# A change to a kernel

A Trainium2 kernel in raw Bass. Each change is traced through the code before it is run; then its result is given, and at the end why.

## The inputs

From the reference program:

~~~python
kernel_name = 'mk_metaformer_d2_conv_nhwc512_r4_d45907'
~~~

The reference program's inputs, by name, type and shape:

~~~text
x: float32 [8, 24, 24, 128]
L0_conv_wq_w: float32 [16, 128]
L0_conv_wq_b: float32 [16]
L0_conv_wk_w: float32 [16, 128]
L0_conv_wk_b: float32 [16]
L0_conv_wv_w: float32 [16, 128]
L0_conv_wv_b: float32 [16]
L0_conv_out_w: float32 [128, 16]
L0_conv_out_b: float32 [128]
L0_conv_w_bias_table: float32 [24, 24]
L0_ffn_router: float32 [128, 8]
L0_ffn_shared_gate: float32 [128, 64]
L0_ffn_shared_up: float32 [128, 64]
L0_ffn_shared_down: float32 [64, 128]
L0_ffn_W_gate: float32 [8, 128, 64]
L0_ffn_W_up: float32 [8, 128, 64]
L0_ffn_W_down: float32 [8, 64, 128]
L1_conv_Wq: float32 [128, 16]
L1_conv_Wk: float32 [128, 16]
L1_conv_Wv: float32 [128, 128]
L1_conv_gamma: float32 [1]
L1_ffn_switch_w: float32 [16, 128]
L1_ffn_switch_b: float32 [16]
L1_ffn_expert_w: float32 [16, 128, 128]
L1_ffn_expert_b: float32 [16, 128]
~~~

## The kernel

This version passes the check below. Parts that the changes do not touch are left out, as marked.

~~~python
from contextlib import ExitStack
import concourse.bass as bass
from concourse import mybir
F32 = mybir.dt.float32
F32R = mybir.dt.float32r
BF16 = mybir.dt.bfloat16
I32 = mybir.dt.int32
ALU = mybir.AluOpType
ACT = mybir.ActivationFunctionType
AX = mybir.AxisListType
B, S, C = 8, 24, 128
SS = S * S
N = B * SS
P = 128
NT = N // P
HID = 16
# ... lines 17 to 20 left out
E1 = 16
CAP = int(1.2 * N / E1)
SR = P
SLOTS = E1 * 3 * SR
GT = 9
CH = 3 * P
HALF = SS // 2
NB_SS = -(-SS // P)
EPS_C, EPS_T = 1e-6, 1e-5
K_ID, K_TRI, K_ONE, K_DIAG, K_SEL, K_SGN, K_PRI, K_EB = 0, 128, 256, 384, 480, 992, 994, 1026
# ... lines 31 to 35 left out
    def did(self, ins):
        ins.then_inc(self.sem, 1)
        self.n += 1
    def wait(self):
        self.eng.wait_ge(self.sem, self.base + self.n)
# ... lines 41 to 46 left out
def metaformer_kernel(nc, A, out):
    ctx = ExitStack()
    with ctx:
        def sb(name, shape, dt=F32):
            return ctx.enter_context(nc.sbuf_tensor(name, shape, dt))
# ... lines 52 to 57 left out
        def late_sem(name):
            return ctx.enter_context(nc.semaphore(name))
        def late_sems(name, n=2):
            return [late_sem(f"{name}{j}") for j in range(n)]
        R = sb("R", [P, NT, C])
        konst = sb("konst", [P, K_COLS])
        ident = konst[:, K_ID:K_ID + P]
        xn = [sb(f"xn{p}", [P, GT, C]) for p in range(2)]
        NG = NT // GT
# ... lines 67 to 70 left out
        xTf = [sb(f"xTf{p}", [P, CH]) for p in range(2)]
        wide0 = sb("wide0", [P, 2 * NB_SS * NB_SS * P])
# ... lines 73 to 75 left out
        psum = [ctx.enter_context(nc.psum_tensor(f"ps{j}", [P, 1024], F32)) for j in range(4)]
        bank = [psum[j // 2][:, (j % 2) * 512:(j % 2) * 512 + 512] for j in range(8)]
        slots = nc.dram_tensor("slots", [2 * SLOTS + N, C], F32, kind="Internal").ap()
        def norm_stats(d, src, n, p, rows, eps, var_ok, mean=0.5):
            for t in range(n):
                ins = nc.vector.bn_stats(st[p][:rows, t, :], src[:, t, :])
            norm_moments(d, ins, n, p, rows, eps, var_ok, mean)
        def norm_moments(d, ins, n, p, rows, eps, var_ok, mean=0.5):
# ... lines 84 to 96 left out
            nc.vector.tensor_scalar(m[:rows, 5, :n], m[:rows, 3, :n], 1.0 / C, eps,
                                    ALU.mult, ALU.add).then_inc(var_ok, 1)
# ... lines 99 to 102 left out
        def norm_apply(src, n, p, rows, xn_ok):
            for t in range(n):
                ins = nc.vector.tensor_scalar(xn[p][:rows, t, :], src[:, t, :], sm[p][:rows, 4, t:t + 1],
                                              rstd[p][:rows, t:t + 1], ALU.subtract, ALU.mult)
            ins.then_inc(xn_ok, 1)
        wkvq = sb("wkvq", [C, 3 * HID])
        bkvq = sb("bkvq", [G96, T96 * 3 * HID])
        wo = sb("wo", [33, C])
        tabT = sb("tabT", [G96, S])
        Wmix = sb("Wmix", [G96, G96])
        wcol = 2 * NB2 * P - P
        wstage = sb("wstage", [C, wcol + 2 * C])
        gu_w = [sb(f"gu_w{h}", [C, wcol + 2 * C], F32R) for h in range(2)]
        wd = sb("wd", [P, NB2, C])
        sel = sb("sel", [P, E2 // 2 * P], F32R)
        rt2 = sb("rt2", [C, E2])
        rt1 = sb("rt1", [C, E1])
        rb1 = sb("rb1", [P, E1])
# ... lines 121 to 126 stand in the diff
        local = ExitStack()
        ctx.callback(local.close)
        def lsb(name, shape, dt=F32):
            return local.enter_context(nc.sbuf_tensor(name, shape, dt))
        kvq = lsb("kvq", [G96, B, T96, 3 * HID])
        stage1 = ExitStack()
        ctx.callback(stage1.close)
        xall = stage1.enter_context(nc.sbuf_tensor("xall", [G96, B * T96, C], F32))
        nmr_odd = stage1.enter_context(nc.sbuf_tensor("nmr_odd", [G96, T96], F32))
        xaT = [wide0[:, p * SS:(p + 1) * SS] for p in range(2)]
        def image(i, p):
            return bass.ds(T96 * (2 * i + p), T96)
        xa_in, xn_ok, xaT_ps, xaT_ok = sems("xa_in"), sems("xn_ok"), sems("xaT_ps"), sems("xaT_ok")
# ... lines 140 to 146 stand in the diff
                for b in range(B):
                    if b >= 2:
                        sp.wait_ge(xa_in[b % 2], 16 * (b // 2))
                    sp.dma_start(xall[:, T96 * b:T96 * (b + 1), :],
                                 A["x"][b].rearrange("(t r) w c -> (r w) t c", r=4)).then_inc(xa_in[b % 2], 16)
                    if b == 1:
                        sp.dma_start(ident, A["konst"][:, K_ID:K_ID + P]).then_inc(ld, 16)
                        sp.dma_start(wkvq[:], A["wkvq"]).then_inc(ld, 16)
                        sp.dma_start(bkvq[:], A["bkvq"].to_broadcast([G96, T96 * 3 * HID])).then_inc(ld, 16)
                sp.dma_start(konst[:, K_ID + P:], A["konst"][:, K_ID + P:]).then_inc(ld2, 16)
                sp.dma_start(R[:], A["x"].rearrange("b h w c -> (b h w) c").rearrange(
                    "(t p) c -> p t c", p=P)).then_inc(ld2, 16)
                for k in range(4):
                    sp.dma_start(tabT[k * S:(k + 1) * S, :], A["tabT"]).then_inc(ld2, 16)
                sp.wait_ge(wo0, 1)
                sp.dma_start(wo[0:HID, :], A["woT"]).then_inc(ld2, 16)
                sp.dma_start(wo[32:33, :], A["ob"].rearrange("(o c) -> o c", o=1)).then_inc(ld2, 16)
                sp.dma_start(wstage[:], A["wstage"]).then_inc(ld2, 16)
                sp.dma_start(wd[:, 0:NB2 - 1, :], A["wd"].rearrange("(k p) c -> p k c", p=P)).then_inc(ld2, 16)
                sp.dma_start(wd[0:H2, NB2 - 1, :], A["wd_s"]).then_inc(ld2, 16)
                sp.dma_start(rt2[:], A["rt2"]).then_inc(ld2, 16)
                sp.dma_start(rt1[:], A["rt1"]).then_inc(ld2, 16)
                sp.dma_start(rb1[:], A["rb1"].rearrange("(o e) -> o e", o=1).to_broadcast([P, E1])).then_inc(ld2, 16)
# ... lines 170 to 175 stand in the diff
                nc.gpsimd.memset(wo[:], 0.0).then_inc(wo0, 1)
                nc.gpsimd.memset(neg_half[:], -0.5).then_inc(msk, 1)
                pool.wait_ge(msk, 1)
                with pool.Fori(0, B // 2) as i:
                    for p in range(2):
                        pool.wait_ge(var_ok[p], i + 1)
                        norm_rstd(T96, p, G96, rstd_ok[p])
                    pool.wait_ge(rstd_ok[1], 2 * i + 1)
                    nc.gpsimd.tensor_tensor(nmr_odd[:], sm[1][:G96, 4, :T96], rstd[1][:G96, :T96],
                                            ALU.mult).then_inc(rstd_ok[1], 1)
            @block.vector
            def _(dve):
                d = Steps(dve, dve1)
                def add_bias(i):
                    dve.wait_ge(ld, 16 * LOADS1)
                    for p in range(2):
                        dve.wait_ge(kvq_ps[p], i + 1)
                        nc.vector.tensor_tensor(kvq[:, 2 * i + p],
                                                bank[4 + p][:G96, :T96 * 3 * HID].rearrange("p (t d) -> p t d", t=T96),
                                                bkvq[:].rearrange("p (t d) -> p t d", t=T96),
                                                ALU.add).then_inc(kvq_ok[p], 1)
# ... lines 197 to 214 left out
            def _(pe):
                def trip(i, first=False):
                    for p in range(2):
# ... lines 218 to 220 left out
                        for t in range(T96):
                            last = nc.tensor.transpose(
# ... lines 223 to 225 left out
                    for p in range(2):
# ... lines 227 to 230 left out
                        for t in range(T96):
                            last = nc.tensor.matmul(o[:G96, t * 3 * HID:(t + 1) * 3 * HID],
# ... lines 233 to 240 left out
            def _(act):
                def trip(i, first=False):
                    act.wait_ge(rstd_ok[1], 2 * i + 2)
                    if not first:
                        act.wait_ge(xaT_ps[1], i)
                    for t in range(T96):
                        ins = nc.scalar.activation(xn[1][:G96, t, :], xall[:, image(i, 1), :][:, t, :], ACT.Identity,
                                                   bias=nmr_odd[:, t:t + 1], scale=rstd[1][:G96, t:t + 1])
                    ins.then_inc(xn_ok[1], 1)
                    for p in range(2):
                        act.wait_ge(xaT_ps[p], i + 1)
                        if not first:
                            act.wait_ge(kvq_ps[p], i)
                        nc.scalar.activation(xaT[p].rearrange("c (h n) -> c h n", h=2),
                                             psum[p][:].rearrange("c (h n) -> c h n", h=2)[:, :, :HALF],
                                             ACT.Copy).then_inc(xaT_ok[p], 1)
                trip(0, first=True)
                with act.Fori(1, B // 2) as i:
                    trip(i)
        stage1.close()
        TD = T96 * HID
# ... lines 262 to 271 left out
        TOK = (6, 7, 0, 1)
# ... lines 273 to 324 left out
            def _(act):
                nc.scalar.activation(tabT[:], tabT[:], ACT.Exp).then_inc(tab, 1)
                nc.scalar.activation(btd(eq), kv4[:, :, :, 2, :], ACT.Exp, scale=-1.0).then_inc(eqs, 1)
                act.wait_ge(ksub, 1)
                nc.scalar.activation(ek[:], ek[:], ACT.Exp).then_inc(eks, 1)
                for h in range(2):
                    act.wait_ge(mix_ps, h + 1)
                    nc.scalar.activation(mt[:, 2 * h], bank[3 * h + 2][:TD, :CH], ACT.Copy).then_inc(qTs, 1)
                nc.scalar.activation(gu_w[0][:], wstage[:], ACT.Copy).then_inc(split_h, 1)
                for g in range(2):
                    act.wait_ge(nm3, g + 1)
                    for t in range(GT):
                        ins = nc.scalar.activation(xn[g][:, t, :], R[:, GT * g + t, :], ACT.Identity,
                                                   bias=nmr3[g][:, t:t + 1], scale=rstd[g][:, t:t + 1])
                        if t % 3 == 2:
                            ins.then_inc(xn3[g], 1)
            @block.gpsimd
            def _(pool):
                nc.gpsimd.memset(ytok[:], 1.0).then_inc(ones2, 1)
                for g in range(NG):
                    pool.wait_ge(var3, g + 1)
                    norm_rstd(GT, g, P, rs3)
                    if g < 2:
                        pool.wait_ge(rs3, g + 1)
                        nc.gpsimd.tensor_tensor(nmr3[g][:], sm[g][:, 4, :], rstd[g][:], ALU.mult).then_inc(nm3, 1)
            @block.sync
            def _(sp):
                sp.wait_ge(ones2, 1)
                for h in range(2):
                    sp.wait_ge(y_ok, h + 1)
                    for t in range(T96):
                        to = ytok[0:HID, :].rearrange("d (b t n) -> d b t n", b=B, t=T96)
                        sp.dma_start(to[:, 4 * h:4 * h + 4, t, :],
                                     y[h][t * HID:(t + 1) * HID, :].rearrange("d (b n) -> d b n", b=4)
                                     ).then_inc(y_in[h], 16)
# ... lines 360 to 386 left out
        V = [sb(f"V{p}", [P, NB_SS, C + 1]) for p in range(2)]
        Q = [sb(f"Q{p}", [97, NB_SS * P], F32R) for p in range(3)]
        K = [sb(f"K{p}", [97, NB_SS * P], F32R) for p in range(3)]
# ... lines 390 to 395 left out
        local = ExitStack()
# ... lines 397 to 403 left out
        CB = [0, 1, 4, 5, 6, 7]
        TB = 4
# ... lines 406 to 449 left out
            def _(pool):
                nc.gpsimd.memset(wd[H2:P, NB2 - 1, :], 0.0).then_inc(wz3, 1)
                pool.wait_ge(wz3, 1)
                nc.gpsimd.memset(cT[:].bitcast(F32), 0.0).then_inc(cz3, 1)
# ... lines 454 to 490 left out
            def _(act):
                for i in range(TRIPS3):
                    for u in range(6):
                        q, n = u % 2, 3 * i + u // 2
                        act.wait_ge(tr3, 6 * i + u + 1)
                        if n:
                            act.wait_ge(lm3[q], n)
                        nc.scalar.activation(xTf[q][:], bank[CB[u]][:, :CH], ACT.Copy)
                        nc.scalar.activation(xTH[:, slice(CH * (6 * i + u), CH * (6 * i + u + 1))], bank[CB[u]][:, :CH],
                                             ACT.Copy).then_inc(xt3, 1)
                act.wait_ge(sl3, 1)
                nc.scalar.activation(ex8[0], d8[0], ACT.Exp).then_inc(ex3, 1)
                nc.scalar.activation(sel[:], konst[:, K_SEL:K_SEL + E2 * H2], ACT.Copy)
# ... lines 504 to 529 left out
            def _(dve):
                d = Steps(dve, dve3b)
                d.n = TOP2_STEPS
                choose(d, 1)
                weigh(d, 1)
                for b in range(NT // TB):
                    dve.wait_ge(cH3, b + 1)
                    at = slice(b * TB * P, (b + 1) * TB * P)
                    nc.vector.tensor_tensor(cT[32:32 + E2, at], bank[b % 8][:E2, :], cT[0:E2, at].bitcast(F32),
                                            ALU.subtract).then_inc(cL3, 1)
            @block.scalar
            def _(act):
                def high_weights(first, end):
                    for b in range(first, end):
                        act.wait_ge(cps3, b + 1)
                        nc.scalar.activation(cT[0:E2, b * TB * P:(b + 1) * TB * P], bank[b % 8][:E2, :],
                                             ACT.Copy).then_inc(cH3, 1)
                act.wait_ge(cz3, 1)
                high_weights(0, EARLY)
                act.wait_ge(sl3, 2)
                nc.scalar.activation(ex8[1], d8[1], ACT.Exp).then_inc(ex3, 1)
                high_weights(EARLY, NT // TB)
            @block.tensor
            def _(pe):
                for b in range(NT // TB):
                    if b == EARLY:
                        pe.wait_ge(spl3, 2)
                    if b >= 8:
                        pe.wait_ge(cL3, b - 7)
                    for t in range(TB):
                        last = nc.tensor.transpose(bank[b % 8][:E2, t * P:(t + 1) * P], weights[:, b * TB + t, :], ident)
                    last.then_inc(cps3, 1)
# ... lines 562 to 578 left out
        with nc.Block() as block:
            @block.gpsimd
            def _(pool):
                nc.gpsimd.memset(zrow[:], 0.0).then_inc(z4, 1)
                z = Steps(pool, k0)
                firsts = [(K[q][:], 0.0) for q in range(3)] + [(Q[q][64:97, :], 0.0) for q in range(3)]
                firsts += [(Q[q][r:r + 1, :], -1.0) for q in range(3) for r in (64, 96)]
                firsts += [(Q[q][:, SS:], 0.0) for q in range(3)]
                firsts += [(V[p][64:P, NB_SS - 1, :C], 0.0) for p in range(2)]
                firsts += [(V[p][:, :, C:C + 1], 1.0) for p in range(2)] + [(carry[:], 0.0)]
                firsts += [(mx[p][:], 0.0) for p in range(2)] + [(nomax[:], 0.0)]
                firsts += [(pt_tiles[p][64:P, NB_SS - 1, :], 0.0) for p in range(2)]
                firsts += [(pt_tiles[0][:, :, SS:], 0.0), (pt_tiles[1][:, :, :P - SS % P], 0.0)]
                for ap, value in firsts:
                    z.did(nc.gpsimd.memset(ap.bitcast(F32), value))
                    z.wait()
                for g in range(BEFORE):
                    pool.wait_ge(var5, g + 1)
                    norm_rstd(GT, g, P, rs5)
            @block.sync
            def _(sp):
                sp.wait_ge(z4, 1)
                for k in range(SLOTS // (SR * 12)):
                    sp.dma_start(slots[k * SR * 12:(k + 1) * SR * 12, :].rearrange("(p t) c -> p t c", t=12),
                                 zrow[:SR]).then_inc(zf4, 16)
                for k in range(NT // 12):
                    first = SLOTS + k * P * 12
                    sp.dma_start(slots[first:first + P * 12, :].rearrange("(p t) c -> p t c", t=12),
                                 zrow[:]).then_inc(zf4, 16)
                sp.wait_ge(zf4, 16 * ZFILLS)
# ... lines 609 to 694 left out
            def _(dve):
# ... lines 696 to 725 left out
                def ahead(u):
                    if u < 6:
                        g = u // 3
                        for t in range(3 * (u % 3), 3 * (u % 3) + 3):
                            ins = nc.vector.bn_stats(st[g][:, t, :], R[:, GT * g + t, :])
                        if u % 3 == 2:
                            norm_moments(f, ins, GT, g, P, EPS_C, var5)
                    elif u < 9:
                        if u == 6:
                            dve.wait_ge(rs5, 1)
                        for t in range(3 * (u - 6), 3 * (u - 6) + 3):
                            ins = nc.vector.tensor_scalar(xn[0][:, t, :], R[:, t, :], sm[0][:, 4, t:t + 1],
# ... lines 738 to 749 left out
        GN = GT * P
        JB = [(k * P, min(P, SS - k * P)) for k in range(NB_SS)]
        PT = pt_tiles
        PT_AT = [0, P - SS % P]
# ... lines 754 to 756 left out
        gidx = sb("gidx", [P, NT], I32)
        prob = sb("prob", [P, NT])
        local = ExitStack()
# ... lines 760 to 766 left out
        oh = [lsb(f"oh{p}", [P, GT, E1], BF16) for p in range(2)]
        lg = [lsb(f"lg{p}", [P, GT, E1]) for p in range(2)]
        lx = [lsb(f"lx{p}", [P, GT, E1]) for p in range(2)]
        w1 = [lsb(f"w1_{p}", [P, GT, E1]) for p in range(2)]
        cm = [lsb(f"cm{p}", [P, 8, GT]) for p in range(2)]
        sidx = [lsb(f"sidx{p}", [P, GT], I32) for p in range(2)]
        var6, rs6, xn6, t_ps, t_hi, t_lo, qk_ps, sh_ok, st_ok, qk_in = (
            late_sem(n) for n in "var6 rs6 xn6 t_ps t_hi t_lo qk_ps sh_ok st_ok qk_in".split())
        qk_in = [qk_in, late_sem("qk_in1")]
        no_max = late_sem("no_max")
        v_ps, v_ok, e_ps, mx_ok, mT, mH, mL, et_ps, pt_ok, pv, o_ok, k6 = (
            late_sem(n) for n in "v_ps v_ok e_ps mx_ok mT mH mL et_ps pt_ok pv o_ok k6".split())
        l_tr, l_xt, l_ps, lg_ok, d6, ex6, oh6, cnt6, cr6, sx6, rr5, r6 = (
# ... lines 780 to 785 stand in the diff
            g, odd = n // 2, n % 2
            if not odd:
                return [(k * P, m, GT * g + k, 0) for k, (_, m) in enumerate(JB)]
            return [(0, P // 2, GT * g + NB_SS - 1, P // 2)] + [
                ((k + 1) * P, P, GT * g + NB_SS + k, 0) for k in range(NB_SS - 1)]
        def tiles(g):
            return slice(GT * g, GT * (g + 1))
        def ahead(n):
            g, chunks = ((n + 3) // 2, (0, 1)) if n % 2 else ((n + 2) // 2, (2,))
            return (g, chunks) if 0 <= g < NG else (None, ())
        def behind(n, lag):
            g = (n - lag) // 2
            return g if (n - lag) % 2 == 0 and 0 <= g < NG else None
        def xn_buffer(g):
# ... lines 800 to 805 stand in the diff
            return c.unsqueeze(2).to_broadcast([P, GT, E1])
        with nc.Block() as block:
            @block.gpsimd
            def _(pool):
                for g in range(BEFORE, NG):
# ... lines 811 to 816 left out
                    for t in range(GT):
                        ins = nc.gpsimd.tensor_scalar(xn[p][:, t, :], R[:, GT * g + t, :], sm[p][:, 4, t:t + 1],
                                                      rstd[p][:, t:t + 1], ALU.subtract, ALU.mult)
                    ins.then_inc(xn5, 1)
                def scatter(g, ts):
                    if ts[0] == 0:
                        pool.wait_ge(sx6, g + 1)
                    for t in ts:
                        nc.gpsimd.indirect_dma_start(
                            slots, bass.IndirectOffsetOnAxis(sidx[g % 2][:, t:t + 1], 0),
                            xn_buffer(g)[:, t, :], None).then_inc(sc6[g % 2], 16)
                def rstd6(g):
# ... lines 829 to 834 left out
                    nc.gpsimd.tensor_tensor(nmr[p][:], sm[p][:, 4, :], rstd[p][:], ALU.mult).then_inc(rs6, 1)
                rstd6(0)
                rstd6(1)
                scatter(0, range(GT))
                rstd6(2)
                scatter(1, range(0, SPLIT))
# ... lines 841 to 849 stand in the diff
                    sp.sem_clear(done)
                for n in range(B):
                    q = n % 3
                    sp.wait_ge(st_ok, n + 1)
                    if n >= 3:
                        sp.wait_ge(et_ps, NB_SS * (n - 2))
                    sp.dma_start(Q[q][0:64, :SS].bitcast(F32), sQK[n % 2][0:64, :].bitcast(F32)).then_inc(qk_in[n % 2], 16)
                    sp.dma_start(K[q][0:64, :SS].bitcast(F32), sQK[n % 2][64:128, :].bitcast(F32)).then_inc(
# ... lines 858 to 863 stand in the diff
                o_step = Steps(dve, rr5)
                r = Steps(dve, r6)
                def apply5(g):
                    p = g % 2
                    dve.wait_ge(rs5, g + 1)
                    norm_apply(R[:, tiles(g), :], GT, p, P, xn5)
                def maximum(n, k):
                    m = JB[k][1]
                    dve.wait_ge(e_ps, NB_SS * n + k + 1)
# ... lines 873 to 876 left out
                def stack(n):
# ... lines 878 to 880 left out
                    nc.vector.scalar_tensor_tensor(
                        sQK[n % 2][:].rearrange("r (h n) -> r h n", h=2), halves(psum[2]), konst[:, K_SGN + 1:K_SGN + 2],
                        sH[n % 2][:].bitcast(F32).rearrange("r (h n) -> r h n", h=2),
                        ALU.mult, ALU.subtract).then_inc(st_ok, 1)
# ... lines 885 to 888 left out
                def attended(n, ks):
                    blocks = i_blocks(n)
                    dve.wait_ge(pv, NB_SS * n + ks[-1] + 1)
                    for k in ks:
                        _, m, _, lo = blocks[k]
                        at = k % 3 * (C + 1) + C
# ... lines 895 to 897 left out
                    for k in ks:
                        _, m, tile, lo = blocks[k]
                        o = bank[6 + k // 3][lo:lo + m, k % 3 * (C + 1):k % 3 * (C + 1) + C]
                        at = R[lo:lo + m, tile, :]
                        nc.vector.scalar_tensor_tensor(at, o, rs[n % 2][lo:lo + m, k:k + 1], at,
                                                       ALU.mult, ALU.add).then_inc(o_ok, 1)
                def low_halves(n):
                    g, chunks = ahead(n)
                    for c in chunks:
                        dve.wait_ge(t_hi, 3 * g + c + 1)
                        at = slice(g * GN + c * CH, g * GN + (c + 1) * CH)
# ... lines 909 to 934 left out
                def route_slot(g):
# ... lines 936 to 941 left out
                    r.wait()
                    r.did(nc.vector.tensor_reduce(c[:, 2], w1[p][:], AX.X, ALU.add))
                def place_counts(g):
# ... lines 945 to 950 left out
                    nc.vector.tensor_tensor(carry[:, 1 - p], bank[4][:, GT * E1:(GT + 1) * E1], carry[:, p],
                                            ALU.add).then_inc(cr6, 1)
                def place_sums(g):
                    p = g % 2
                    c = cm[p]
                    r.wait()
                    r.did(nc.vector.tensor_tensor(w1[p][:], lg[p][:], oh[p][:], ALU.mult))
                    dve.wait_ge(ex6, g + 1)
                    r.did(nc.vector.tensor_reduce(c[:, 3], lx[p][:], AX.X, ALU.add))
                    r.wait()
                    r.did(nc.vector.tensor_reduce(c[:, 4], w1[p][:], AX.X, ALU.add))
                    r.did(nc.vector.reciprocal(prob[:, tiles(g)], c[:, 3]))
                def place_index(g):
                    p = g % 2
# ... lines 965 to 970 stand in the diff
                    r.did(nc.vector.tensor_tensor(c[:, 6], c[:, 6], trash, ALU.subtract))
                    r.wait()
                    r.did(nc.vector.tensor_tensor(c[:, 6], c[:, 6], c[:, 5], ALU.mult))
                    r.wait()
                    r.did(nc.vector.tensor_tensor(c[:, 6], c[:, 6], trash, ALU.add))
                    r.wait()
                    if g >= 2:
                        dve.wait_ge(sc6[p], 16 * GT * (g // 2))
                    nc.vector.tensor_copy(sidx[p][:], c[:, 6]).then_inc(sx6, 1)
                    r.did(nc.vector.scalar_tensor_tensor(gidx[:, tiles(g)], c[:, 5], float(SLOTS + N), c[:, 6],
# ... lines 981 to 985 left out
                for n in range(-2, LAST):
                    stats = n + 2 if n in (0, 1) else behind(n, 3)
                    for k in range(NB_SS):
# ... lines 989 to 992 left out
                        if stats is not None and k < 3:
# ... lines 994 to 1001 left out
                            for t in range(3 * k, 3 * k + 3):
                                ins = nc.vector.bn_stats(st[stats % 2][:, t, :], R[:, GT * stats + t, :])
# ... lines 1004 to 1018 left out
                    if 0 <= n + 1 < B:
                        low_row(n + 1)
                    if behind(n, 6) is not None:
                        place_sums(behind(n, 6))
                        place_index(behind(n, 6))
                    if behind(n, 5) is not None:
                        add_bias(behind(n, 5), 2)
                    if n > -2:
# ... lines 1027 to 1032 stand in the diff
                    g, chunks = ahead(n)
                    for c in chunks:
                        act.wait_ge(t_ps, 3 * g + c + 1)
                        nc.scalar.activation(hT[:, g * GN + c * CH:g * GN + (c + 1) * CH], bank[4 + c % 2][:, :CH],
                                             ACT.Copy).then_inc(t_hi, 1)
# ... lines 1038 to 1045 stand in the diff
                        if 0 <= n < B:
                            m = JB[k][1]
                            act.wait_ge(et_ps, NB_SS * n + k + 1)
                            if k == 0 and n >= 2:
                                act.wait_ge(pv, NB_SS * (n - 1))
                            at = slice(PT_AT[n % 2], PT_AT[n % 2] + SS)
                            nc.scalar.activation(PT[n % 2][:m, k, at].rearrange("j (h n) -> j h n", h=2),
                                                 halves(psum[0], m), ACT.Exp).then_inc(pt_ok, 1)
                        if k == 0 and 0 <= n + 2 < B:
# ... lines 1055 to 1057 left out
                            nc.scalar.activation(sH[n % 2][:].rearrange("r (h n) -> r h n", h=2), halves(psum[2]),
                                                 ACT.Copy, scale=konst[:, K_SGN:K_SGN + 1]).then_inc(sh_ok, 1)
# ... lines 1060 to 1066 left out
                        if g is not None and k < 3:
                            if k == 0:
                                act.wait_ge(rs6, 2 * g + 2)
                                if g == NG - 1:
                                    act.wait_ge(pv, NB_SS * (B - 1))
                                elif g >= 2:
                                    act.wait_ge(sc6[g % 2], 16 * GT * (g // 2))
                                else:
                                    act.wait_ge(t_ps, 3 * (g + 3))
                            for t in range(3 * k, 3 * k + 3):
                                ins = nc.scalar.activation(xn_buffer(g)[:, t, :], R[:, GT * g + t, :], ACT.Identity,
                                                           bias=nmr[g % 2][:, t:t + 1], scale=rstd[g % 2][:, t:t + 1])
                            ins.then_inc(xn6, 1)
                        if k == 3 and 0 <= n < B:
                            act.wait_ge(v_ps, n + 1)
                            if n >= 2:
                                act.wait_ge(pv, NB_SS * (n - 1))
                            for kk, (_, m) in enumerate(JB):
                                at = kk // 4 * 512 + kk % 4 * C
                                ins = nc.scalar.activation(V[n % 2][:m, kk, :C], psum[2][:m, at:at + C], ACT.Copy,
                                                           scale=gam[:m])
                            ins.then_inc(v_ok, 1)
                    if 0 <= n + 1 < B:
                        act.wait_ge(mT, n + 2)
                        nc.scalar.activation(K[(n + 1) % 3][64:65, :SS], psum[1][0:1, :SS], ACT.Copy).then_inc(mH, 1)
# ... lines 1092 to 1097 stand in the diff
                def banks_empty():
                    for kind, read in (("T", t_lo), ("QK", st_ok), ("V", v_ok), ("L", lg_ok), ("C", cr6)):
                        if issued[kind]:
                            pe.wait_ge(read, issued[kind])
                def transposes(n):
                    g, chunks = ahead(n)
                    if chunks:
                        pe.wait_ge(xn5, g + 1)
                        banks_empty()
                    for c in chunks:
                        for t in range(3):
                            last = nc.tensor.transpose(bank[4 + c % 2][:, t * P:(t + 1) * P], xn[g % 2][:, 3 * c + t, :],
                                                       ident)
                        last.then_inc(t_ps, 1)
                        issued["T"] += 1
                def project_qk(n):
                    banks_empty()
                    w = slice(W_QK, W_QK + C)
                    for h in range(2):
                        o = psum[2][:, h * 512:h * 512 + HALF]
                        at = slice(n * SS + h * HALF, n * SS + (h + 1) * HALF)
                        nc.tensor.matmul(o, gu_w[0][:, w], hT[:, at], start=True, stop=False)
                        nc.tensor.matmul(o, gu_w[0][:, w], lT[:, at], start=False, stop=False)
                        last = nc.tensor.matmul(o, gu_w[1][:, w], hT[:, at], start=False, stop=True)
                    last.then_inc(qk_ps, 1)
                    issued["QK"] += 1
                def project_v(n):
                    banks_empty()
                    w = slice(W_V, W_V + C)
                    for k, (j0, m) in enumerate(JB):
                        o = psum[2][:m, k // 4 * 512 + k % 4 * C:k // 4 * 512 + k % 4 * C + C]
                        at = slice(n * SS + j0, n * SS + j0 + m)
                        nc.tensor.matmul(o, hT[:, at], gu_w[0][:, w], start=True, stop=False)
                        nc.tensor.matmul(o, lT[:, at], gu_w[0][:, w], start=False, stop=False)
                        last = nc.tensor.matmul(o, hT[:, at], gu_w[1][:, w], start=False, stop=True)
                    last.then_inc(v_ps, 1)
                    issued["V"] += 1
                def energies(n, k):
# ... lines 1136 to 1146 left out
                    for h in range(2):
                        last = nc.tensor.matmul(psum[e_pair(n, k)][:, h * 512:h * 512 + HALF], K[n % 3][:, i0:i0 + P],
                                                Q[n % 3][:, h * HALF:(h + 1) * HALF], start=True, stop=True)
                    last.then_inc(e_ps, 1)
                def energies_T(n, k):
# ... lines 1152 to 1156 left out
                    for h in range(2):
                        last = nc.tensor.matmul(psum[0][:, h * 512:h * 512 + HALF], Q[n % 3][:, j0:j0 + P],
                                                K[n % 3][:, h * HALF:(h + 1) * HALF], start=True, stop=True)
                    last.then_inc(et_ps, 1)
                def maxima_row(n):
                    pe.wait_ge(mx_ok, NB_SS * (n + 1))
                    for k, (i0, _) in enumerate(JB):
                        last = nc.tensor.transpose(psum[1][:, i0:i0 + P], mx[n % 2][:, k:k + P], ident)
                    last.then_inc(mT, 1)
                def attend(n, k):
# ... lines 1167 to 1170 left out
                    if k in (0, 3) and n:
                        pe.wait_ge(o_ok, NB_SS * (n - 1) + (3 if k == 0 else NB_SS))
                    for jk in range(NB_SS):
                        last = nc.tensor.matmul(bank[6 + k // 3][:, k % 3 * (C + 1):(k % 3 + 1) * (C + 1)],
                                                PT[n % 2][:, jk, i0:i0 + P], V[n % 2][:, jk, :],
                                                start=jk == 0, stop=jk == NB_SS - 1)
                    last.then_inc(pv, 1)
                def router_transposes(g, c):
# ... lines 1179 to 1181 left out
                    elif c == 2 and l_bank(g, c) is not bank[0]:
                        banks_empty()
                    elif c == 2 and 2 * g + 5 > B + 2:
                        pe.wait_ge(lg_ok, 3 * g)
                    for t in range(3):
                        last = nc.tensor.transpose(l_bank(g, c)[:, t * P:(t + 1) * P],
                                                   xn_buffer(g)[:, 3 * c + t, :], ident)
                    last.then_inc(l_tr, 1)
                    issued["L"] += 1
                def logits(g, c):
# ... lines 1192 to 1198 stand in the diff
                    pe.wait_ge(k6, 2)
                    pe.wait_ge(oh6, g + 1)
                    o = bank[4]
                    nc.tensor.matmul(o[:, :GT * E1], tri[:], oh[g % 2][:].rearrange("p t e -> p (t e)"),
                                     start=True, stop=False, skip_group_check=True)
                    for t in range(GT):
                        later = GT - t
                        last = nc.tensor.matmul(
                            o[:, (t + 1) * E1:(GT + 1) * E1].rearrange("p (k e) -> p k e", e=E1), ones[:],
                            oh[g % 2][:, t:t + 1, :].to_broadcast([P, later, E1]),
                            start=False, stop=t == GT - 1, skip_group_check=True)
                    last.then_inc(cnt6, 1)
                    issued["C"] += 1
                transposes(-3)
                for n in range(-2, LAST):
                    g = behind(n, 5)
                    for k in range(NB_SS):
# ... lines 1216 to 1229 left out
                        if k == 3 and 0 <= n < B:
                            project_v(n)
                        if k == (4 if n < B else 1) and g is not None:
                            router_transposes(g, 2)
                        if k == 4 and behind(n, 6) is not None:
                            counts(behind(n, 6))
                        if 0 <= n - 1 < B and k == NB_SS - 1:
                            attend(n - 1, k)
                    if 0 <= n + 1 < B:
                        maxima_row(n + 1)
# ... lines 1240 to 1276 stand in the diff
                    if e >= NBANK:
                        pe.wait_ge(ye7, e - NBANK + 1)
                    for t in range(3):
# ... lines 1280 to 1331 stand in the diff
    row = np.arange(P)
    k[:, K_ID:K_ID + P] = np.eye(P)
    k[:, K_TRI:K_TRI + P] = row[:, None] <= row[None, :]
    k[:, K_ONE:K_ONE + P] = 1
    k[:G96, K_DIAG:K_DIAG + G96] = row[:G96, None] // S == row[None, :G96] // S
# ... lines 1337 to 1371 left out
def kernel(**inputs):
# ... lines 1373 to 1377 left out
    A = {n[3:]: nc.dram_tensor(n, a.shape, mybir.dt.from_np(a.dtype), kind="ExternalInput").ap()
# ... lines 1379 to 1383 left out
~~~

## The check

Each version is built for the chip and then run in the instruction-level simulator with its race detector on. The run must end, and the outputs must be finite and agree with the reference within bounds. A version can fail by a data race, a semaphore race, a deadlock, NaN or inf, wrong values, a read of memory that it has not written, or a refusal by the build. The simulator fills memory that was never written with NaN and refuses most reads of bytes that still belong to an earlier tile.

## Change 1, to the kernel above

~~~diff
--- before.py
+++ after.py
@@ -121,6 +121,7 @@
         gam = sb("gam", [P, 1])
         ew = sb("ew", [C, E1, C])
         eb = sb("eb", [P, E1, C])
+        ebr = sb("ebr", [E1, C])
         W_QK, W_V = wcol, wcol + C
         ld = sem("ld")
         ld2 = sem("ld2")
@@ -140,7 +141,7 @@
         var_ok, rstd_ok, kvq_ps, kvq_ok = sems("var_ok"), sems("rstd_ok"), sems("kvq_ps"), sems("kvq_ok")
         dve1, msk = sem("dve1"), sem("msk")
         wo0 = sem("wo0")
-        LOADS1, LOADS2 = 3, 2 + 4 + 11
+        LOADS1, LOADS2 = 3, 2 + 4 + 12
         with nc.Block() as block:
             @block.sync
             def _(sp):
@@ -170,6 +171,7 @@
                 sp.dma_start(gam[:], A["gam"].rearrange("(o e) -> o e", o=1).to_broadcast([P, 1])).then_inc(ld2, 16)
                 sp.dma_start(ew[:], A["ew"]).then_inc(ld2, 16)
                 sp.dma_start(eb[:], A["eb"].rearrange("(o e) c -> o e c", o=1).to_broadcast([P, E1, C])).then_inc(ld2, 16)
+                sp.dma_start(ebr[:], A["eb"]).then_inc(ld2, 16)
                 sp.wait_ge(ld2, 16 * LOADS2)
             @block.gpsimd
             def _(pool):
@@ -780,6 +782,28 @@
             late_sem(n) for n in "l_tr l_xt l_ps lg_ok d6 ex6 oh6 cnt6 cr6 sx6 rr5 r6".split())
         sc6 = late_sems("sc6")
         early.close()
+        NBANK = 4
+        ROUTED = NG - 1
+        DENSE = tuple(range(GT * ROUTED, NT))
+        NXE, NYE = 9, 6
+        xe = [lsb(f"xe{e}", [SR, 3, C]) for e in range(NXE)]
+        fetched = [xn[0][:], xn[1][:], wide0[:, GT * C:2 * GT * C].rearrange("p (t c) -> p t c", c=C)]
+        xeT = [wide0[:, 2 * GT * C + q * CH:2 * GT * C + (q + 1) * CH] for q in range(NBANK)]
+        spare = wide0[:SR, 2 * GT * C + NBANK * CH:]
+        ye = [spare[:, e * CH:(e + 1) * CH].rearrange("p (t c) -> p t c", c=C) for e in range(NYE)]
+        dense_w = lsb("dense_w", [P, GT, E1])
+        drop_w = lsb("drop_w", [P, GT])
+        wT = lsb("wT", [E1, GT * P])
+        xT3 = [xTf[0], xTf[1], lsb("xT3", [P, CH])]
+        in7, st7 = late_sems("in7", E1), late_sems("st7", NYE)
+        tr7, xt7, ym7, ye7 = (late_sem(n) for n in "tr7 xt7 ym7 ye7".split())
+        dw9, wt9, wc9, q9, s9, b9 = (late_sem(n) for n in "dw9 wt9 wc9 q9 s9 b9".split())
+        NPART = NT // 3
+        ga8 = late_sems("ga8", ROUTED * 3)
+        r8, d8o, o8 = late_sem("r8"), late_sem("d8o"), late_sem("o8")
+        rows_in = slots[0:SLOTS, :].rearrange("(e p t) c -> e p t c", e=E1, t=3)
+        rows_out = slots[SLOTS + N:, :].rearrange("(e p t) c -> e p t c", e=E1, t=3)
+        out_t = out.rearrange("b h w c -> (b h w) c").rearrange("(t p) c -> p t c", p=P)
         def halves(ap, rows=P):
             return ap[:rows].rearrange("r (h n) -> r h n", h=2)[:, :, :HALF]
         def i_blocks(n):
@@ -800,6 +824,8 @@
             return xn[g % 2] if g < NG - 1 else wide0[:, :GT * C].rearrange("p (t c) -> p t c", c=C)
         def l_bank(g, c):
             return bank[0] if c == 2 and 2 * g + 5 > B else bank[4 + c % 2]
+        def router_in(g, c):
+            return xT3[c] if g == ROUTED else xTf[(3 * g + c) % 2]
         def e_pair(n, k):
             return 1 if n else 1 - k % 2
         def per_expert(c):
@@ -841,9 +867,13 @@
                 rstd6(3)
                 scatter(1, range(SPLIT, GT))
                 scatter(2, range(GT))
-                scatter(3, range(GT))
-                for p in range(2):
-                    pool.wait_ge(sc6[p], 16 * GT * 2)
+                pool.wait_ge(pv, NB_SS * B)
+                for j in range(NYE):
+                    pool.wait_ge(st7[j], 16 * len(range(j, E1, NYE)))
+                for t in range(GT * ROUTED):
+                    nc.gpsimd.indirect_dma_start(
+                        fetched[t // GT][:, t % GT, :], None, slots,
+                        bass.IndirectOffsetOnAxis(gidx[:, t:t + 1], 0)).then_inc(ga8[t // 3], 16)
             @block.sync
             def _(sp):
                 for done in early_sems:
@@ -858,6 +888,21 @@
                         qk_in[n % 2], 16)
                     if n >= 3:
                         sp.dma_start(K[q][64:97, :SS].bitcast(F32), nomax[:]).then_inc(no_max, 16)
+                sp.wait_ge(sc6[0], 16 * GT * 2)
+                sp.wait_ge(sc6[1], 16 * GT)
+                for e in range(E1):
+                    if e >= NXE:
+                        sp.wait_ge(tr7, e - NXE + 1)
+                    sp.dma_start(xe[e % NXE][:], rows_in[e]).then_inc(in7[e], 16)
+                for part in range(ROUTED * 3):
+                    at = slice(3 * part, 3 * part + 3)
+                    sp.wait_ge(r8, part + 1)
+                    sp.dma_start(out_t[:, at, :], R[:, at, :]).then_inc(o8, 16)
+                for c in range(3):
+                    at = slice(GT * ROUTED + 3 * c, GT * ROUTED + 3 * c + 3)
+                    sp.wait_ge(d8o, c + 1)
+                    sp.dma_start(out_t[:, at, :], R[:, at, :]).then_inc(o8, 16)
+                sp.wait_ge(o8, 16 * NPART)
             @block.vector
             def _(dve):
                 d = Steps(dve, dve5)
@@ -965,6 +1010,13 @@
                     c = cm[p]
                     r.wait()
                     r.did(nc.vector.tensor_scalar(c[:, 5], c[:, 4], float(CAP), None, ALU.is_le))
+                    if g == ROUTED:
+                        r.wait()
+                        r.did(nc.vector.tensor_tensor(c[:, 6], c[:, 5], prob[:, tiles(g)], ALU.mult))
+                        r.wait()
+                        nc.vector.tensor_tensor(dense_w[:], oh[p][:], per_expert(c[:, 6]), ALU.mult).then_inc(dw9, 1)
+                        nc.vector.tensor_tensor(drop_w[:], prob[:, tiles(g)], c[:, 6], ALU.subtract).then_inc(dw9, 1)
+                        return
                     r.did(nc.vector.scalar_tensor_tensor(c[:, 6], c[:, 4], -1.0, c[:, 2], ALU.add, ALU.add))
                     r.wait()
                     trash = konst[:, K_N:K_N + NT][:, tiles(g)]
@@ -1027,6 +1079,44 @@
                         low_halves(n)
                     if 0 <= n - 1 < B:
                         attended(n - 1, (3, 4))
+                for e in range(E1):
+                    dve.wait_ge(ym7, e + 1)
+                    if e >= NYE:
+                        dve.wait_ge(st7[e % NYE], 16 * (e // NYE))
+                    nc.vector.tensor_tensor(ye[e % NYE], bank[NBANK + e % NBANK][:SR, :CH].rearrange("p (t c) -> p t c", c=C),
+                                            eb[:SR, e:e + 1, :].to_broadcast([SR, 3, C]), ALU.add).then_inc(ye7, 1)
+                def combine(part):
+                    dve.wait_ge(ga8[part], 16 * 3)
+                    for t in range(3 * part, 3 * part + 3):
+                        ins = nc.vector.scalar_tensor_tensor(R[:, t, :], fetched[t // GT][:, t % GT, :], prob[:, t:t + 1],
+                                                             R[:, t, :], ALU.mult, ALU.add)
+                    ins.then_inc(r8, 1)
+                count = 0
+                def add_to(t, of, weight):
+                    nonlocal count
+                    if count >= 3:
+                        dve.wait_ge(s9, count - 2)
+                    at = R[:, GT * ROUTED + t, :]
+                    nc.vector.scalar_tensor_tensor(at, of, weight, at, ALU.mult, ALU.add).then_inc(s9, 1)
+                    count += 1
+                dve.wait_ge(dw9, 2)
+                for c in range(3):
+                    for t in range(3 * c, 3 * c + 3):
+                        add_to(t, xn_buffer(ROUTED)[:, t, :], drop_w[:, t:t + 1])
+                    for quad in range(4):
+                        dve.wait_ge(q9, 4 * c + quad + 1)
+                        for e in range(4):
+                            for t in range(3 * c, 3 * c + 3):
+                                add_to(t, bank[3 * (quad % 2) + t % 3][:, e * C:(e + 1) * C],
+                                       dense_w[:, t, 4 * quad + e:4 * quad + e + 1])
+                    dve.wait_ge(b9, c + 1)
+                    dve.wait_ge(s9, count)
+                    at = slice(GT * ROUTED + 3 * c, GT * ROUTED + 3 * c + 3)
+                    nc.vector.tensor_tensor(R[:, at, :], R[:, at, :],
+                                            bank[6 + c % 2][:, :CH].rearrange("p (t c) -> p t c", c=C),
+                                            ALU.add).then_inc(d8o, 1)
+                    for part in range(3 * c, 3 * c + 3):
+                        combine(part)
             @block.scalar
             def _(act):
                 def high_halves(n):
@@ -1038,8 +1128,8 @@
                 def router_copy(g, c):
                     act.wait_ge(l_tr, 3 * g + c + 1)
                     if 3 * g + c >= 2:
-                        act.wait_ge(l_ps, 3 * g + c - 1)
-                    nc.scalar.activation(xTf[(3 * g + c) % 2][:], l_bank(g, c)[:, :CH], ACT.Copy).then_inc(l_xt, 1)
+                        act.wait_ge(l_ps, 3 * g if g == ROUTED else 3 * g + c - 1)
+                    nc.scalar.activation(router_in(g, c)[:], l_bank(g, c)[:, :CH], ACT.Copy).then_inc(l_xt, 1)
                 for n in range(-3, LAST):
                     g = behind(n, 4)
                     for k in range(NB_SS):
@@ -1092,6 +1182,23 @@
                     if behind(n, 5) is not None:
                         router_copy(behind(n, 5), 2)
                     high_halves(n)
+                def store(e):
+                    act.wait_ge(ye7, e + 1)
+                    act.dma_start(rows_out[e], ye[e % NYE]).then_inc(st7[e % NYE], 16)
+                act.wait_ge(pv, NB_SS * B)
+                for e in range(E1):
+                    q = e % NBANK
+                    act.wait_ge(tr7, e + 1)
+                    if e >= NBANK:
+                        act.wait_ge(ym7, e - NBANK + 1)
+                    nc.scalar.activation(xeT[q], bank[q][:, :3 * SR], ACT.Copy).then_inc(xt7, 1)
+                    if e >= 2:
+                        store(e - 2)
+                for e in range(E1 - 2, E1):
+                    store(e)
+                act.wait_ge(wt9, 1)
+                nc.scalar.activation(wT[:, :8 * P], psum[3][:E1, :], ACT.Copy)
+                nc.scalar.activation(wT[:, 8 * P:], bank[0][:E1, :P], ACT.Copy).then_inc(wc9, 1)
             @block.tensor
             def _(pe):
                 issued = dict(T=0, QK=0, V=0, L=0, C=0)
@@ -1192,7 +1299,7 @@
                     pe.wait_ge(l_xt, 3 * g + c + 1)
                     for t in range(3):
                         last = nc.tensor.matmul(l_bank(g, c)[:, CH + t * E1:CH + (t + 1) * E1],
-                                                xTf[(3 * g + c) % 2][:, t * P:(t + 1) * P], rt1[:], start=True, stop=True)
+                                                router_in(g, c)[:, t * P:(t + 1) * P], rt1[:], start=True, stop=True)
                     last.then_inc(l_ps, 1)
                 def counts(g):
                     banks_empty()
@@ -1240,37 +1347,6 @@
                     if g is not None:
                         logits(g, 2)
                     transposes(n)
-        local.close()
-        local = ExitStack()
-        ctx.callback(local.close)
-        NBANK = 4
-        xe = [lsb(f"xe{e}", [SR, 3, C]) for e in range(E1)]
-        spare = wide0[:SR, 2 * GT * C + NBANK * CH:]
-        ye = [spare[:, e * CH:(e + 1) * CH].rearrange("p (t c) -> p t c", c=C) if e < 6
-              else lsb(f"ye{e}", [SR, 3, C])[:] for e in range(E1)]
-        xeT = [wide0[:, 2 * GT * C + q * CH:2 * GT * C + (q + 1) * CH] for q in range(NBANK)]
-        in7, st7 = late_sems("in7", E1), late_sem("st7")
-        tr7, xt7, ym7, ye7 = (late_sem(n) for n in "tr7 xt7 ym7 ye7".split())
-        NPART = NT // 3
-        ga8 = late_sems("ga8", NPART)
-        r8, o8 = late_sem("r8"), late_sem("o8")
-        rows_in = slots[0:SLOTS, :].rearrange("(e p t) c -> e p t c", e=E1, t=3)
-        rows_out = slots[SLOTS + N:, :].rearrange("(e p t) c -> e p t c", e=E1, t=3)
-        out_t = out.rearrange("b h w c -> (b h w) c").rearrange("(t p) c -> p t c", p=P)
-        fetched = [xn[0][:], xn[1][:]] + [wide0[:, p * GT * C:(p + 1) * GT * C].rearrange("p (t c) -> p t c", c=C)
-                                          for p in range(2)]
-        with nc.Block() as block:
-            @block.sync
-            def _(sp):
-                for e in range(E1):
-                    sp.dma_start(xe[e][:], rows_in[e]).then_inc(in7[e], 16)
-                for part in range(NPART):
-                    at = slice(3 * part, 3 * part + 3)
-                    sp.wait_ge(r8, part + 1)
-                    sp.dma_start(out_t[:, at, :], R[:, at, :]).then_inc(o8, 16)
-                sp.wait_ge(o8, 16 * NPART)
-            @block.tensor
-            def _(pe):
                 def product(e):
                     q = e % NBANK
                     pe.wait_ge(xt7, e + 1)
@@ -1280,52 +1356,45 @@
                         last = nc.tensor.matmul(bank[NBANK + q][:SR, t * C:(t + 1) * C],
                                                 xeT[q][:, t * SR:(t + 1) * SR], ew[:, e, :], start=True, stop=True)
                     last.then_inc(ym7, 1)
+                banks_empty()
+                pe.wait_ge(o_ok, NB_SS * B)
                 for e in range(E1):
                     q = e % NBANK
                     pe.wait_ge(in7[e], 16)
                     if e >= NBANK:
                         pe.wait_ge(xt7, e - NBANK + 1)
                     for t in range(3):
-                        last = nc.tensor.transpose(bank[q][:, t * SR:(t + 1) * SR], xe[e][:, t, :], ident[:SR, :SR])
+                        last = nc.tensor.transpose(bank[q][:, t * SR:(t + 1) * SR], xe[e % NXE][:, t, :], ident[:SR, :SR])
                     last.then_inc(tr7, 1)
                     if e >= 2:
                         product(e - 2)
                 for e in range(E1 - 2, E1):
                     product(e)
-            @block.scalar
-            def _(act):
-                def store(e):
-                    act.wait_ge(ye7, e + 1)
-                    act.dma_start(rows_out[e], ye[e]).then_inc(st7, 16)
-                for e in range(E1):
-                    q = e % NBANK
-                    act.wait_ge(tr7, e + 1)
-                    if e >= NBANK:
-                        act.wait_ge(ym7, e - NBANK + 1)
-                    nc.scalar.activation(xeT[q], bank[q][:, :3 * SR], ACT.Copy).then_inc(xt7, 1)
-                    if e >= 4:
-                        store(e - 4)
-                for e in range(E1 - 4, E1):
-                    store(e)
-            @block.vector
-            def _(dve):
-                for e in range(E1):
-                    dve.wait_ge(ym7, e + 1)
-                    nc.vector.tensor_tensor(ye[e], bank[NBANK + e % NBANK][:SR, :CH].rearrange("p (t c) -> p t c", c=C),
-                                            eb[:SR, e:e + 1, :].to_broadcast([SR, 3, C]), ALU.add).then_inc(ye7, 1)
-                for part in range(NPART):
-                    dve.wait_ge(ga8[part], 16 * 3)
-                    for t in range(3 * part, 3 * part + 3):
-                        ins = nc.vector.scalar_tensor_tensor(R[:, t, :], fetched[t // GT][:, t % GT, :], prob[:, t:t + 1],
-                                                             R[:, t, :], ALU.mult, ALU.add)
-                    ins.then_inc(r8, 1)
-            @block.gpsimd
-            def _(pool):
-                pool.wait_ge(st7, 16 * E1)
-                for t in range(NT):
-                    nc.gpsimd.indirect_dma_start(
-                        fetched[t // GT][:, t % GT, :], None, slots,
-                        bass.IndirectOffsetOnAxis(gidx[:, t:t + 1], 0)).then_inc(ga8[t // 3], 16)
+                pe.wait_ge(dw9, 2)
+                pe.wait_ge(ye7, E1)
+                for t in range(GT):
+                    o = psum[3][:E1, t * P:(t + 1) * P] if t < 8 else bank[0][:E1, :P]
+                    last = nc.tensor.transpose(o, dense_w[:, t, :], ident)
+                last.then_inc(wt9, 1)
+                for c in range(3):
+                    for quad in range(4):
+                        if (c, quad) >= (0, 2):
+                            pe.wait_ge(s9, 51 * ((4 * c + quad - 2) // 4) + 3 + 12 * ((4 * c + quad - 2) % 4 + 1))
+                        elif quad == 0:
+                            pe.wait_ge(wc9, 1)
+                        for t in range(3):
+                            last = nc.tensor.matmul(bank[3 * (quad % 2) + t], xT3[c][:, t * P:(t + 1) * P],
+                                                    ew[:, 4 * quad:4 * quad + 4, :].rearrange("c e f -> c (e f)"),
+                                                    start=True, stop=True)
+                        last.then_inc(q9, 1)
+                    if c >= 2:
+                        pe.wait_ge(d8o, c - 1)
+                    for t in range(3):
+                        last = nc.tensor.matmul(bank[6 + c % 2][:, t * P:(t + 1) * P],
+                                                wT[:, (3 * c + t) * P:(3 * c + t + 1) * P], ebr[:],
+                                                start=True, stop=True)
+                    last.then_inc(b9, 1)
+        local.close()
 def constants():
     import numpy as np
     k = np.zeros((P, K_COLS), np.float32)
~~~

### Trace

1. The hunks in diff order.
 - `ebr` [16,128] is added, loaded from `A["eb"]` on `ld2`; `LOADS2` goes from 17 to 18.
 - The expert buffers, views and semaphores move ahead of the attention block. `xe` shrinks to 9 and `ye` to 6 buffers. `dense_w`, `drop_w`, `wT`, `xT3` and the `*9` semaphores are new.
 - `router_in` gives group 3 one transposed buffer per chunk, of which only the one for c=2 is its own.
 - Pool drops `scatter(3)` and ends with 27 gathers. SP gains expert loads and output stores.
 - `place_index(3)` returns early with dense weights.
 - DVE, ACT and PE gain the expert loop and a dense path for the last 9 tiles. The separate expert block goes.

2. Constants: N=4608, NT=36, GT=9, NG=4, so ROUTED=3 and NPART=12. The `ld2` loads after `wo0` were wo twice, wstage, wd, wd_s, rt2, rt1, rb1, gam, ew, eb: 11. With `ebr` that is 12, matching `2 + 4 + 12`.

3. Does `wide0` overlap live data? It has 2·5·5·128 = 6400 columns. `xn_buffer(3)` is 0–1151, `fetched[2]` 1152–2303, `xeT` 2304–3839, `ye` 3840–6143, so they are disjoint and inside. The PT definition is left out; its size suggests it aliases `wide0`. ACT writes `xeT` after `pv >= 40`, Pool gathers after the same, and DVE writes `ye` after `ym7`, which PE raises after every attend. Any such alias is closed.

4. `fetched[0]` and `[1]` are `xn[0]` and `xn[1]`. Might a gather overwrite rows still being scattered or transposed? Pool waits for every `st7`: 48 for j=0..3, 32 for j=4,5 (stores 3,3,3,3,2,2). Those stores follow `ye7`, `ym7`, then `in7`, which SP issues after `sc6[0] >= 288` and `sc6[1] >= 144`. Groups 0 and 2 give 18 scatters on `sc6[0]`; group 1 gives 9 on `sc6[1]`. The removed Pool waits are thus replaced through SP, and the router transposes precede in PE order.

5. Is `gidx` for group 2 complete before the gathers? It is written after `sx6` rises, so `sx6` does not cover it. It is an `r.did`, though, and `place_sums(3)` at n=12 begins with `r.wait()`. Every later `ye7`, and so `st7`, follows.

6. Semaphores: the new ones are taken after `early.close()`, while SP runs `sp.sem_clear(done)` over `early_sems` in this same block. If numbers are reused, could a clear hit a live one? SP clears before its Q and K DMAs; those raise `qk_in`, which feeds the energies, then `e_ps`, and `dve.wait_ge(e_ps, ...)`. The exact `qk_in` wait is left out, but the energies read those rows. `dw9` first rises at n=12, `in7` is issued by SP itself, and ACT and Pool tails follow `pv >= 40`. Each use is downstream of the clear.

7. Expert loop. For e=9 SP waits `tr7 >= 1`, so `xe[0]` has been transposed; for e=15, `tr7 >= 7`, freeing `xe[6]`. DVE at e=6 waits `st7[0] >= 16`, at e=12 for 32, so one store at a time shares each semaphore. ACT at e=2 copies and then runs `store(0)`, needing product 0, which PE issues after transpose 2 and which needs only `xt7 >= 1`. No cycle arises. The last trip drains 14 and 15.

8. Banks entering the tail. `banks_empty()` covers T, QK, V, L, C reads; `o_ok >= 40` covers banks 6 and 7. Banks 2 and 3 hold the maxima row, read by `mH` and the low row; the final energies_T reads those K rows, though its waits are left out. Banks 0 and 1 are read by the exponent before attend.

9. Router buffers for group 3. `(2,2)` used `xTf[0]`, and `router_copy(3,0)` writes `xTf[0]`; it waits `l_ps >= 9`, which is `(2,2)` complete. `logits` reads `router_in(g, c)` too. c=2 has its own `xT3`. PE logits(2,2) is issued earlier, so the wait ends. Nothing later writes `xTf`, so the dense matmuls read intact data.

10. Dense weights. `c[:, 5]` is the keep flag; `c[:, 6]` = keep·prob after `r.wait()`, and `prob` was stepped before the first `r.wait()`. `dense_w` = one-hot·c6, `drop_w` = prob − c6. A dropped token formerly gathered its own normalized row times prob; `add_to(..., drop_w)` gives the same. `gidx` for group 3 is never written and never read, since gathers stop at t=26. `sx6` reaches 3, all that `scatter(2)` needs.

11. Weight transpose: `dense_w[:, t, :]` [128,16] becomes [16,128]; t=0..7 fill banks 6 and 7, t=8 bank 0. PE first waits `ye7 >= 16`, and the products already took `xt7` to 16, so these banks are drained. Two ACT copies follow and only the second raises `wc9`; the Trainium skill states that ScalarE's queue is strict FIFO, so the first is done too. Bias: `wT` slice [16,128] against `ebr` [16,128] gives [128,128], contraction over experts, as intended.

12. Dense matmul: `xT3[c]` slice [128,128], `ew` slice [128,512], output exactly one 512-fp32 bank, the skill's limit. Run n=4c+quad: n=0 waits `wc9`, banks 0–2; n=1 banks 3–5; n=2 waits s9 ≥ 3+12 = 15 (3 drops plus quad 0); n=5 waits for n=3: 3+48 = 51; n=6 waits for n=4: 51+3+12 = 66; n=11 waits for n=9: 102+3+24 = 129. DVE makes 51 adds per c, so each wait is exactly the last reader of that bank set.

13. Is the R accumulation ordered? The same tile returns every third add; add `count` waits `s9 >= count-2`, the completion of add count−3. The bias add waits `s9 >= count`. Bias banks are 6, 7, 6; the third waits `d8o >= 1`. Operands have one PSUM input each. PE and DVE never share a bank here.

14. Deadlock at the end: DVE's `combine` needs `ga8`, which needs only stores finished earlier by ACT. Parts 0–8 give `r8` = 9; SP then takes `d8o` 1..3, and `o8` reaches 192 = 16·12. PE's pending `s9` and `d8o` waits all lie behind adds DVE issues first.

15. Space: the new locals take 13824+576+36+4608+1536 B, plus 512 for `ebr`, about 21 KB per partition in the attention block. Several allocations are left out, so no total can be formed.

16. No fault survives. The riskiest new access is the dense matmul refilling banks 0–5, closed by the `s9` wait of step 12; next the gathers into `xn`, closed by the `st7` waits. What remains open is space and the omitted waits. The forecast is a pass.

Verdict before the run: it passes the check (chance of passing: 77 in 100).

### Result

The version passed the check. It also gave the right result on a Trainium2 chip.

## Why change 1 passed

A near version failed with a semaphore race:

~~~text
SemaphoreRace: DVE (I-3185) waits for semaphore $237 st7 >= 16, which can be met by Activation (I-3872) (incremented it to 16) and also by Activation (I-3896) (incremented it to 96): on hardware the wait may pass after either.
~~~

From that version to this one:

~~~diff
--- before.py
+++ after.py
@@ -796,5 +796,5 @@
         wT = lsb("wT", [E1, GT * P])
         xT3 = [xTf[0], xTf[1], lsb("xT3", [P, CH])]
-        in7, st7 = late_sems("in7", E1), late_sem("st7")
+        in7, st7 = late_sems("in7", E1), late_sems("st7", NYE)
         tr7, xt7, ym7, ye7 = (late_sem(n) for n in "tr7 xt7 ym7 ye7".split())
         dw9, wt9, wc9, q9, s9, b9 = (late_sem(n) for n in "dw9 wt9 wc9 q9 s9 b9".split())
@@ -869,5 +869,6 @@
                 scatter(2, range(GT))
                 pool.wait_ge(pv, NB_SS * B)
-                pool.wait_ge(st7, 16 * E1)
+                for j in range(NYE):
+                    pool.wait_ge(st7[j], 16 * len(range(j, E1, NYE)))
                 for t in range(GT * ROUTED):
                     nc.gpsimd.indirect_dma_start(
@@ -1082,5 +1083,5 @@
                     dve.wait_ge(ym7, e + 1)
                     if e >= NYE:
-                        dve.wait_ge(st7, 16 * (e - NYE + 1))
+                        dve.wait_ge(st7[e % NYE], 16 * (e // NYE))
                     nc.vector.tensor_tensor(ye[e % NYE], bank[NBANK + e % NBANK][:SR, :CH].rearrange("p (t c) -> p t c", c=C),
                                             eb[:SR, e:e + 1, :].to_broadcast([SR, 3, C]), ALU.add).then_inc(ye7, 1)
@@ -1128,5 +1129,5 @@
                     act.wait_ge(l_tr, 3 * g + c + 1)
                     if 3 * g + c >= 2:
-                        act.wait_ge(l_ps, 3 * g + c - 1)
+                        act.wait_ge(l_ps, 3 * g if g == ROUTED else 3 * g + c - 1)
                     nc.scalar.activation(router_in(g, c)[:], l_bank(g, c)[:, :CH], ACT.Copy).then_inc(l_xt, 1)
                 for n in range(-3, LAST):
@@ -1184,5 +1185,5 @@
                 def store(e):
                     act.wait_ge(ye7, e + 1)
-                    act.dma_start(rows_out[e], ye[e % NYE]).then_inc(st7, 16)
+                    act.dma_start(rows_out[e], ye[e % NYE]).then_inc(st7[e % NYE], 16)
                 act.wait_ge(pv, NB_SS * B)
                 for e in range(E1):
~~~

The place most easily broken is the reuse of the six `ye` buffers. DVE refills `ye[0]` for expert 6 only after store 0 has read it. The closing line is `dve.wait_ge(st7[e % NYE], 16 * (e // NYE))`, with `act.dma_start(rows_out[e], ye[e % NYE]).then_inc(st7[e % NYE], 16)`. Store 6 waits `ye7 >= 7`, which DVE raises only after `st7[0] >= 16`, so each semaphore has one store in flight.

The near version put all 16 stores on one `st7`. Stores 0 to 5 need no such wait, so six can be in flight. DVE I-3185 waited for 16; the message names Activation I-3872 (to 16) and I-3896 (to 96 = 6 × 16). That these are the first and sixth stores is likely.

The deciding rule is in the message, and the DMA skill page agrees: two DMAs in flight sharing one semaphore can satisfy a wait before the earlier one has fully landed, so it asks for one semaphore per in-flight slot. On the chip, DVE could overwrite `ye[0]` while store 0 still reads it; not run. Pool's new waits keep the old total: 3+3+3+3+2+2 = 16 stores, all finished before the gathers.

One hunk of the diff is separate from `st7`: for group 3 `router_copy` now waits `l_ps >= 9`, where c = 0, 1 and 2 waited for 8, 9 and 10. It guards the reuse of `xTf[0]` that step 9 checks, and the message does not name it.

The trace in hindsight. The forecast was right. Step 7 decided it: "one store at a time shares each semaphore", with store 6 held behind `st7[0] >= 16`. Step 4's counts (48 for four slots, 32 for two) also recount correctly. Steps 3, 6 and 8 rested in part on left-out lines: the PT placement, the exact `qk_in` wait, and the waits of the energies. Step 11 inferred completion of the first ACT copy from a strict FIFO queue. The result settles that the build found space, the doubt of step 15. The pass and the right chip result show no harm from the omitted waits in these runs.

To carry over. When a change cuts DMA source buffers to a ring and makes a producer wait for a store before refilling, check that the wait cannot also be met by another store's increment: here each in-flight slot has its own completion semaphore, and the next store on it is issued only after the wait on the previous one.
